# A change to a kernel

A Trainium2 kernel in raw Bass. Each change is traced through the code before it is run; then its result is given, and at the end why.

## The inputs

The reference program's inputs, by name, type and shape:

~~~text
L0_attn_x: float32 [4, 1024, 256]
L0_attn_Wq: float32 [256, 256]
L0_attn_Wk: float32 [256, 256]
L0_attn_Wv: float32 [256, 256]
L0_attn_Wf1: float32 [256, 32]
L0_attn_Wf2: float32 [32, 256]
L0_attn_Wbeta: float32 [256, 8]
L0_attn_Wog1: float32 [256, 32]
L0_attn_Wog2: float32 [32, 256]
L0_attn_norm_w: float32 [256]
L0_attn_Wo: float32 [256, 256]
L0_ffn_w1: float32 [8, 1024, 256]
L0_ffn_w2: float32 [8, 256, 512]
L0_ffn_router_w: float32 [8, 256]
~~~

## The kernel

This version passes the check below. Parts that the changes do not touch are left out, as marked.

~~~python
import numpy as np
from contextlib import ExitStack
import concourse.bass as bass
from concourse import mybir
F32 = mybir.dt.float32
I32 = mybir.dt.int32
U32 = mybir.dt.uint32
ALU = mybir.AluOpType
ACT = mybir.ActivationFunctionType
AX = mybir.AxisListType
P = 128
BATCH, SEQ, DIM = 4, 1024, 256
TOKENS = BATCH * SEQ
KCH = DIM // P
EXPERTS, INNER, TOPK = 8, 512, 2
# ... lines 16 to 30 left out
HEADS, HD = 8, 32
HQ = P // HD
CHAINS = (HEADS // HQ) * BATCH
RANK = 32
EPS = 1e-6
CT = 16
SUB = 2 * CT
UN = 16
PT = CT * UN
PASSES = SEQ // PT
GS = CT + 1
# ... lines 42 to 49 left out
FG = 2 * RANK + HEADS
def clear(nc, sems):
    nums = sorted(s.num for s in sems)
    starts = [n for i, n in enumerate(nums) if i == 0 or nums[i - 1] != n - 1]
    ends = [n for i, n in enumerate(nums) if i == len(nums) - 1 or nums[i + 1] != n + 1]
# ... lines 55 to 86 left out
    link(dve.scalar_tensor_tensor(out=tmp[:, :], in0=tmp[:, :], scalar=-0.5, in1=var[:, :], op0=ALU.mult, op1=ALU.mult))
    link(dve.scalar_tensor_tensor(out=root[:, :], in0=tmp[:, :], scalar=1.5, in1=root[:, :], op0=ALU.add, op1=ALU.mult))
class Routing:
    def __init__(self, lasting, sb, sem, banks, rw, ident, rows, slot_u):
        self.rw, self.ident = rw, ident
# ... lines 92 to 94 left out
        self.mean, self.var, self.rstd, self.dm = (sb(n, [P, GT]) for n in ("mean", "var", "rstd", "dm"))
        self.prob, self.rank, self.both, self.slot, self.pick = (
            sb(n, [P, GT, EXPERTS]) for n in ("prob", "rank", "both", "slot", "pick"))
# ... lines 98 to 102 left out
        (self.s_stat, self.s_var, self.s_ln, self.s_std, self.s_xn, self.s_tr, self.s_xt, self.s_gate, self.s_sub, self.s_exp,
         self.s_both, self.s_cnt, self.s_rows, self.s_own) = (
            sem("r_" + n) for n in "stat var ln std xn tr xt gate sub exp both cnt rows own".split())
# ... lines 106 to 123 left out
    def link(self, dve, ins):
        self.links += 1
        ins.then_inc(self.s_own, 1)
        dve.wait_ge(self.s_own, self.links)
    def stats_vector(self, dve, x, i):
        dve.bn_stats(self.stats[:, i, :], x[:, i, :]).then_inc(self.s_stat, 1)
    def moments_vector(self, dve, g):
        r = self
        def link(ins):
            r.link(dve, ins)
# ... lines 134 to 140 left out
        dve.scalar_tensor_tensor(out=r.var[:, :], in0=r.dm[:, :], scalar=0.25, in1=r.var[:, :],
                                 op0=ALU.mult, op1=ALU.add).then_inc(r.s_var, 1)
    def norm_vector(self, dve, g, x):
# ... lines 144 to 146 left out
        for i in range(GT):
            dve.tensor_scalar(r.rows[b][:, i, 0:DIM], x[:, i, :], r.mean[:, i:i + 1], r.rstd[:, i:i + 1],
                              ALU.subtract, ALU.mult).then_inc(r.s_xn, 1)
    def logits_vector(self, dve, g):
# ... lines 151 to 154 left out
        dve.tensor_tensor(r.prob[:, :, :], logits, r.tmax[:, :].unsqueeze(2).to_broadcast([P, GT, EXPERTS]), ALU.subtract).then_inc(r.s_sub, 1)
    def choose_vector(self, dve, g, meanwhile=None):
        r, b = self, g % len(self.rows)
        cube3, big = [P, GT, EXPERTS], [P, GT, EXPERTS, EXPERTS]
        def link(ins):
            r.link(dve, ins)
# ... lines 161 to 172 left out
        link(dve.tensor_reduce(r.rank[:, :, :], cube(r.beats), AX.X, ALU.add))
        dve.tensor_scalar(r.both[:, :, :], r.rank[:, :, :], float(TOPK), None, ALU.is_lt).then_inc(r.s_both, 1)
        for c in range(TOPK):
            i = dve.tensor_scalar(r.sel[:, c, :, :], r.rank[:, :, :], float(c), None, ALU.is_equal)
        link(i)
        for c in range(TOPK):
            link(dve.tensor_tensor(r.pick[:, :, :], r.sel[:, c, :, :], r.prob[:, :, :], ALU.mult))
            link(dve.tensor_reduce(r.wtop[:, c, :], r.pick[:, :, :], AX.X, ALU.add))
        link(dve.tensor_scalar(r.wtop[:, :, :], r.wtop[:, :, :], 0.5, None, ALU.mult))
        meta = [r.rows[b][:, :, DIM + i] for i in range(4)]
        dve.tensor_copy(meta[0], r.token)
        dve.tensor_tensor(meta[1], r.wtop[:, 0, :], r.wtop[:, 1, :], ALU.subtract)
        dve.tensor_copy(meta[2], r.wtop[:, 1, :])
        link(dve.tensor_tensor(r.pick[:, :, :], r.sel[:, 0, :, :], r.EXPERT.unsqueeze(1).to_broadcast(cube3), ALU.mult))
        link(dve.tensor_reduce(meta[3], r.pick[:, :, :], AX.X, ALU.add))
        link(dve.tensor_scalar(r.token, r.token, float(SEQ // GROUPS), None, ALU.add))
        if meanwhile is not None:
            meanwhile()
        dve.wait_ge(r.s_cnt, 2 * (g + 1))
        before = r.p_c[0][:, 0:GT * EXPERTS].rearrange("p (i e) -> p i e", e=EXPERTS)
        totals = r.p_c[1][:, 0:GT * EXPERTS].rearrange("p (i e) -> p e i", e=EXPERTS)
        for e in range(EXPERTS):
            i = dve.tensor_tensor_scan(r.upto[:, e, :], r.ones[:, 0:GT], totals[:, e, :], 0.0, ALU.mult, ALU.add)
        link(i)
        link(dve.tensor_tensor(r.slot[:, :, :], r.upto[:, :, :].rearrange("p e i -> p i e"), totals.rearrange("p e i -> p i e"), ALU.subtract))
        link(dve.tensor_tensor(r.slot[:, :, :], r.slot[:, :, :], before, ALU.add))
        link(dve.tensor_tensor(r.slot[:, :, :], r.slot[:, :, :], r.next[:, :].unsqueeze(1).to_broadcast(cube3), ALU.add))
        link(dve.tensor_tensor(r.next[:, :], r.next[:, :], r.upto[:, :, GT - 1], ALU.add))
        for c in range(TOPK):
            link(dve.tensor_tensor(r.pick[:, :, :], r.sel[:, c, :, :], r.slot[:, :, :], ALU.mult))
            link(dve.tensor_reduce(r.slot_f[:, c, :], r.pick[:, :, :], AX.X, ALU.add))
        dve.tensor_copy(r.slot_u[b][:, :, :], r.slot_f[:, :, :]).then_inc(r.s_rows, 1)
    def std_scalar(self, act, g):
        act.wait_ge(self.s_var, g + 1)
# ... lines 207 to 216 stand in the diff
            act.copy(r.xt[n % 2][:, :, :].rearrange("p k t -> p (k t)"), r.p_t[n % 2][:, 0:DIM]).then_inc(r.s_xt, 1)
    def choose_scalar(self, act, g):
# ... lines 219 to 225 stand in the diff
            pe.wait_ge(r.s_xt, n + 1)
            if i == 0 and g > 1:
                pe.wait_ge(r.s_sub, g - 1)
            for k in range(KCH):
                t = pe.matmul(r.p_g[g % 2][:, i * EXPERTS:(i + 1) * EXPERTS], r.xt[n % 2][:, k, :], r.rw[:, k, :], start=(k == 0), stop=(k == KCH - 1))
            t.then_inc(r.s_gate, 1)
        for i in range(GT):
            n = GT * g + i
            pe.wait_ge(r.s_xn, n + 1)
            if n >= 2:
                pe.wait_ge(r.s_xt, n - 1)
            for k in range(KCH):
                t = pe.transpose(r.p_t[n % 2][:, k * P:(k + 1) * P], r.rows[b][:, i, k * P:(k + 1) * P], r.ident[:, :])
# ... lines 239 to 244 stand in the diff
        pe.wait_ge(r.s_both, g + 1)
        if g > 0:
            pe.wait_ge(r.s_rows, g)
        flat = r.both[:, :, :].rearrange("p i e -> p (i e)")
        pe.matmul(r.p_c[0][:, 0:GT * EXPERTS], r.lower[:, :], flat, start=True, stop=True).then_inc(r.s_cnt, 1)
        pe.matmul(r.p_c[1][:, 0:GT * EXPERTS], r.ones[:, :], flat, start=True, stop=True).then_inc(r.s_cnt, 1)
def scatter(pool, rows, slot_u, xs, s_scat):
# ... lines 252 to 254 left out
class Table:
# ... lines 256 to 260 left out
    def empty(self, pool, rows, part):
        pool.memset(rows[:, :], 0.0).then_inc(self.s_zero, 1)
        pool.wait_ge(self.s_zero, 1)
        pool.tensor_scalar(rows[:, DIM:DIM + 1], part, float(TOKENS), None, ALU.add)
        pool.memset(rows[:, XW - 1:XW], -1.0).then_inc(self.s_zero, 1)
    def vector(self, dve, r, tb):
        t = self
        need = tb("need", [P, EXPERTS, TOKENS // P])
        cnt, ntile, tend, room = (tb(n, [P, EXPERTS]) for n in ("cnt", "ntile", "tend", "room"))
        done, tile_f = tb("done", [P, SLOTS, EXPERTS]), tb("tile_f", [P, SLOTS])
        def link(ins):
            r.link(dve, ins)
        dve.tensor_copy(t.tail[:, :], r.next[0:1, :]).then_inc(t.s_tail, 1)
        big = [P, EXPERTS, TOKENS // P]
        link(dve.tensor_tensor(cnt[:, :], r.next[:, :], r.FIRST, ALU.subtract))
        link(dve.tensor_tensor(need[:, :, :], cnt[:, :].unsqueeze(2).to_broadcast(big), r.STEPS.unsqueeze(1).to_broadcast(big), ALU.is_gt))
        link(dve.tensor_reduce(ntile[:, :], need[:, :, :], AX.X, ALU.add))
# ... lines 278 to 297 left out
def ffn_first(nc, tag, x_in, x1, a, xs, pool_sems):
    with ExitStack() as ctx:
# ... lines 300 to 305 left out
        psum = [ctx.enter_context(nc.psum_tensor(f"{tag}_bank{i}", [P, 512], F32)) for i in range(8)]
        ident, rw = sb("ident", [P, P]), sb("rw", [P, KCH, EXPERTS])
        wts = Weights(sb, sem)
        table = Table(sb, sem)
        with ExitStack() as rctx:
            def rb(name, shape, dt=F32):
                return sb(name, shape, dt, rctx)
            s_cst, s_init, s_copy = sem("cst"), sem("init"), sem("copy")
# ... lines 314 to 317 left out
            r = Routing(lasting, rb, sem, psum, rw, ident, [rb(f"rows{i}", [P, GT, XW]) for i in range(GROUPS)],
                        [rb(f"slot_u{i}", [P, TOPK, GT], U32) for i in range(GROUPS)])
            with nc.Block() as block:
                @block.sync
                def _(sp):
                    for g in range(GROUPS):
                        for b in range(BATCH):
                            sp.dma_start(x[g][:, 2 * b:2 * b + 2, :], x_in[b * SEQ + g * PT:b * SEQ + (g + 1) * PT, :].rearrange("(i p) d -> p i d", p=P)).then_inc(s_x[g], 16)
                        if g == 0:
                            sp.dma_start(ident[:, :], a["ident"]).then_inc(s_cst, 16)
                            sp.dma_start(rw[:, :, :], a["rwt"]).then_inc(s_cst, 16)
                            Routing.load(sp, lasting, a, s_cst)
                    for g in range(GROUPS):
                        sp.wait_ge(s_x[g], 16 * BATCH)
# ... lines 332 to 338 left out
                    sp.wait_ge(s_copy, 16 * BATCH * GROUPS)
                @block.vector
                def _(dve):
                    dve.wait_ge(s_cst, 16 * 6)
                    r.link(dve, Routing.start(dve, lasting))
                    for g in range(GROUPS + 1):
                        if g < GROUPS:
                            dve.wait_ge(s_x[g], 16 * BATCH)
# ... lines 347 to 382 left out
        experts(nc, ctx, sb, sem, psum, a, ident, table, wts, READY, xs, x1, pool_sems)
        clear(nc, sems)
def ffn_second(nc, tag, a, table, x2, out, xs, pool_sems):
    with ExitStack() as ctx:
# ... lines 387 to 392 left out
        psum = [ctx.enter_context(nc.psum_tensor(f"{tag}_bank{i}", [P, 512], F32)) for i in range(8)]
        ident, s_copy = sb("ident", [P, P]), sem("copy")
# ... lines 395 to 400 left out
        experts(nc, ctx, sb, sem, psum, a, ident, table, Weights(sb, sem), 0, xs, x2, pool_sems, copy_out)
        clear(nc, sems)
class Weights:
# ... lines 404 to 406 left out
    def load(self, sp, a, which):
        for e in which:
            if e > 0:
                sp.wait_ge(self.s, 32 * e)
            sp.dma_start(self.w1[:, e * 2048:(e + 1) * 2048].rearrange("p (k f) -> p k f", k=KCH), a["w1t"][e]).then_inc(self.s, 16)
# ... lines 412 to 414 left out
def experts(nc, ctx, sb, sem, psum, a, ident, table, wts, loaded, xs, total, pool_sems, finish=None):
# ... lines 416 to 420 left out
    first, weight, place_f = ([sb(f"{n}{i}", [P, 1]) for i in range(2)] for n in ("first", "weight", "place_f"))
    s_out = [pool_sems["out0"], pool_sems["out1"]]
# ... lines 423 to 428 left out
    s_xT, s_xTs, s_first, s_place, s_wt = sem("xT"), sem("xTs"), sem("first"), sem("place"), sem("wt")
    s_g, s_u, s_silu, s_act = sem("g"), sem("u"), sem("silu"), sem("act")
    s_now = [sem("gate_now"), sem("up_now")]
    s_y, s_ys, s_go, s_id = sem("y"), sem("ys"), sem("go"), sem("id")
    def early(m):
        return isinstance(m, int) and m < 2
    def fetch(eng, copy, m, b, half):
# ... lines 436 to 438 left out
        copy(half_now[half][b][:, :, :], src.rearrange("p e k f -> p (e k) f")).then_inc(s_now[half], 1)
    with nc.Block() as block:
        @block.sync
        def _(sp):
# ... lines 443 to 448 left out
            sp.dma_start(ident[:, :], a["ident"]).then_inc(s_id, 16)
# ... lines 450 to 462 left out
            if finish is not None:
                for b in range(2):
                    sp.wait_ge(s_out[b], 16 * (PAIRS + 1 - b))
                finish(sp)
        @block.tensor
        def _(pe):
# ... lines 469 to 475 left out
            def up(m, b, half):
                pe.wait_ge(s_now[half], m + 1)
# ... lines 478 to 487 left out
                t.then_inc(s_g if half == 0 else s_u, 1)
            def down(m, b, e):
# ... lines 490 to 496 left out
                t.then_inc(s_y, 1)
# ... lines 498 to 518 left out
        def _(act):
            def step(m, b, last=False):
# ... lines 521 to 523 left out
                act.copy(rowsT[b][:, :], p_x[b]).then_inc(s_xTs, 1)
                act.wait_ge(s_g, m + 1)
                if not early(m):
                    act.wait_ge(s_y, m - 1)
# ... lines 528 to 538 left out
        def _(dve):
            def meta(m, j, b):
# ... lines 541 to 543 left out
                dve.tensor_tensor(first[b][:, :], rows[b][:, DIM + 3:DIM + 4], table.tab_f[:, bass.ds(m, 1)], ALU.is_equal).then_inc(s_first, 1)
                dve.tensor_copy(place_f[b][:, :], rows[b][:, DIM:DIM + 1]).then_inc(s_place, 1)
                dve.wait_ge(s_first, m + 1)
                dve.scalar_tensor_tensor(out=weight[b][:, :], in0=first[b][:, :], scalar=rows[b][:, DIM + 1:DIM + 2], in1=rows[b][:, DIM + 2:DIM + 3],
                                         op0=ALU.mult, op1=ALU.add).then_inc(s_wt, 1)
            def weigh(m, j, b):
                dve.wait_ge(s_y, m + 1)
                if not early(m):
                    dve.wait_ge(s_out[b], 16 * j)
# ... lines 553 to 578 left out
        def _(pool):
            def step(m, j, b):
                pool.wait_ge(s_ys, m + 1)
                if not (isinstance(m, int) and m == 0):
                    pool.wait_ge(s_out[1 - b], 16 * j if b == 0 else 16 * j + 16)
                pool.sem_inc(s_go, 1)
                pool.indirect_dma_start(total, bass.IndirectOffsetOnAxis(ap=place[b][:, 0:1], axis=0), yout[b][:, :], None,
                                        compute_op=ALU.add).then_inc(s_out[b], 16)
# ... lines 587 to 592 left out
            for b in range(2):
                pool.wait_ge(s_out[b], 16 * (PAIRS + 1 - b))
# ... lines 595 to 608 left out
def attn(nc, x1, x2, xs, w, f_scr, table, pool_sems):
    cst = w
    with ExitStack() as ctx:
# ... lines 612 to 614 left out
        psum = [ctx.enter_context(nc.psum_tensor(f"at_bank{i}", [P, 512], F32)) for i in range(2)]
# ... lines 616 to 618 left out
        wq, wk, wv, wo = (last(n, [P, KCH, DIM]) for n in ("wq", "wk", "wv", "wo"))
        nw, rw = last("nw", [P, KCH]), last("rw", [P, KCH, EXPERTS])
        wcat = last("wcat", [P, KCH, FG])
        wrank = last("wrank", [P, DIM])
        ident, headsum, headcol = last("ident", [P, P]), last("headsum", [P, P]), last("headcol", [P, HD])
        epsk, eps4 = last("epsk", [P, 1]), last("eps4", [P, 1])
        mask = last("mask", [P, UN * GS])
        lasting = Routing.lasting(last, cst)
        k, v, gt = (last(n, [P, CHAINS, PT]) for n in ("k", "v", "gt"))
# ... lines 628 to 630 left out
        lf = ek
        fg = last("fg", [FG, BATCH * PT])
        kept_rows, kept_slots = last("kept_rows", [P, GT, XW]), last("kept_slots", [P, TOPK, GT], U32)
        xT = gt[:, :, :].rearrange("p (k c) t -> p k (c t)", k=KCH)
        S = last("S", [P, CHAINS, HD])
# ... lines 636 to 640 left out
        first_rows = {n: begin.enter_context(nc.sbuf_tensor(f"begin_{n}", [P, BATCH * PT // P, DIM], F32)) for n in ("xa", "ya")}
        first_rows["stats"] = begin.enter_context(nc.sbuf_tensor("begin_stats", [P, BATCH * PT // P, 6], F32))
        with nc.Block() as block:
            @block.sync
            def _(sp):
                for b in range(BATCH):
                    sp.dma_start(first_rows["xa"][:, 2 * b:2 * b + 2, :], token_rows(x1, b * SEQ, PT // P)).then_inc(s_x[b // 2], 16)
                for dst, src in ((wq, "wq"), (wk, "wk"), (wv, "wv"), (wo, "wo"), (wcat, "wcat"), (rw, "rwt")):
                    sp.dma_start(dst[:, :, :], w[src]).then_inc(s_w, 16)
                sp.dma_start(wrank[0:RANK, :], w["wf2"]).then_inc(s_w, 16)
                sp.dma_start(wrank[RANK:2 * RANK, :], w["wog2"]).then_inc(s_w, 16)
                sp.dma_start(wrank[2 * RANK:FG, :], cst["negsel"]).then_inc(s_w, 16)
# ... lines 653 to 658 left out
            def _(dve):
# ... lines 660 to 666 left out
                xa, stats = first_rows["xa"], first_rows["stats"]
                for h in range(2):
                    dve.wait_ge(s_x[h], 16 * BATCH // 2)
                    for i in range(h * BATCH * PT // P // 2, (h + 1) * BATCH * PT // P // 2):
                        dve.bn_stats(stats[:, i, :], xa[:, i, :]).then_inc(s_stat, 1)
# ... lines 672 to 684 left out
        def routing(sb, sem, banks):
            return Routing(lasting, sb, sem, banks, rw, ident, [kept_rows], [kept_slots])
# ... lines 687 to 693 left out
                b["xa"], b["ya"] = (sb(n, [P, BATCH * PT // P, DIM], at=z) for n in ("xa", "ya"))
                b["stats"] = sb("stats", [P, BATCH * PT // P, 6], at=z)
        def one(tag, s, nxt):
            scope, sb, sem, sems = emission(tag)
            with scope:
                b = fetched(sem)
                decays_and_triangles(nc, sb, sem, psum, s, env)
                with ExitStack() as z:
                    rows(sb, z, b, nxt is not None)
# ... lines 703 to 714 left out
QUARTERS = [(g, c) for g in range(2) for c in range(2)]
def both(t, g, c):
    return t[:, g * BATCH + 2 * c:g * BATCH + 2 * c + 2, :].rearrange("p c t -> p (c t)")
def between(nc, sb, sem, psum, prev, nxt, env, z, routing):
    (x2, xs, wq, wk, wo, wcat, wrank, ident, headsum, epsk, eps4, k, q, kb, gt, xT, fg, lf, table, pool_sems) = (
        env[n] for n in ("x2 xs wq wk wo wcat wrank ident headsum epsk eps4 k q kb gt xT fg lf table pool_sems").split())
    o, xr, xa, ya, stats = (z[n] for n in ("o", "xr", "xa", "ya", "stats"))
    ends, begins = prev is not None, nxt is not None
    NT = BATCH * PT // P
    JOBS = [(t, w, g, c) for t, w in ((k, wk), (q, wq)) for g, c in QUARTERS]
    SQUARES = [psum[i] for i in (3, 2, 0, 1)]
    def rows(t, n, b, first=0):
        return t[bass.ds(first + b * SEQ + n * PT, PT), :].rearrange("(i p) d -> p i d", p=P)
    with ExitStack() as scope:
# ... lines 729 to 736 stand in the diff
        s_fg, s_fgc, s_bt, s_beta = sem("fg"), sem("fgc"), sem("bt"), sem("beta")
        s_mm, s_ev, s_lv, s_rv = sem("mm"), sem("ev"), sem("lv"), sem("rv")
        s_y, s_sqy, s_ssy, s_ly, s_ry, s_yn, s_wo, s_out = (sem("y" + n) for n in ("y", "sq", "ss", "l", "r", "n", "wo", "out"))
        s_f, s_a, s_e, s_l, s_lf, s_zero = (sem(n) for n in ("f", "a", "e", "l", "lf", "lz"))
        s_sq, s_ss, s_n1, s_n2, s_kn, s_bb, s_kb = (sem(n) for n in ("sq", "ss", "n1", "n2", "kn", "bb", "kb"))
        r = None
        if ends:
            r = routing(lambda n, sh, dt=F32: sb("r_" + n, sh, dt, at=scope), sem, [psum[0], psum[1]] + [psum[3][:, i * P:(i + 1) * P] for i in range(4)])
            if not begins:
                empty = tb("empty", [P, XW])
        with nc.Block() as block:
            @block.sync
            def _(sp):
                stores = 0
                if ends:
                    for b in range(BATCH):
                        sp.wait_ge(s_out, 2 * b + 2)
                        sp.dma_start(rows(x2, prev, b), xr[:, 2 * b:2 * b + 2, :]).then_inc(s_st, 16)
                        stores += 16
                if not begins:
                    table.tails(sp, empty, xs, s_st)
                    stores += 16 * EXPERTS
                if stores:
                    sp.wait_ge(s_st, stores)
            @block.gpsimd
            def _(pool):
# ... lines 763 to 771 stand in the diff
                        pool.tensor_tensor(sqk[j][:, :], both(k, g, c), both(k, g, c), ALU.mult).then_inc(s_sq, 1)
                if ends:
                    if not begins:
                        table.empty(pool, empty, r.part[:, 0:1])
                        pool.wait_ge(r.s_rows, 1)
                        scatter(pool, r.rows[0], r.slot_u[0], xs, pool_sems["scat"])
                        pool.wait_ge(pool_sems["scat"], (PASSES + 1) * (16 * TOPK * GT))
            @block.tensor
            def _(pe):
                def job(j):
                    t, w, g, c = JOBS[j]
                    if j >= 3:
                        pe.wait_ge(s_ev, j - 2)
                    for kc in range(KCH):
# ... lines 786 to 811 stand in the diff
                        for kc in range(KCH):
# ... lines 813 to 826 stand in the diff
                if ends:
                    r.count_tensor(pe, 0)
                if begins:
                    for j in range(4, 8):
                        job(j)
                    for j in range(4):
                        pe.wait_ge(s_sq, j + 1)
                        pe.wait_ge(s_ev, min(j + 5, 8))
                        if j == 0 and ends:
                            pe.wait_ge(r.s_rows, 1)
                        pe.matmul(SQUARES[j][:, :], headsum[:, :], sqk[j][:, :], start=True, stop=True).then_inc(s_ss, 1)
                    pe.wait_ge(s_beta, 1)
                    for j, (g, c) in enumerate(QUARTERS):
                        pe.wait_ge(s_lf, j + 1)
                        pe.matmul(psum[4 + j][:, :], wrank[2 * RANK:FG, g * P:(g + 1) * P], fg[2 * RANK:FG, c * 512:(c + 1) * 512],
                                  start=True, stop=True).then_inc(s_bb, 1)
            @block.scalar
            def _(act):
                def job(j):
                    t, w, g, c = JOBS[j]
                    act.wait_ge(s_mm, j + 1)
                    act.activation(both(t, g, c), psum[j % 3][:, :], ACT.Silu).then_inc(s_ev, 1)
                def turn(i):
# ... lines 850 to 892 stand in the diff
                    for j in range(4):
                        act.wait_ge(s_e, j + 1)
                        act.activation(lg[j][:, :], lg[j][:, :], ACT.Ln, bias=1.0).then_inc(s_l, 1)
                    act.preload_act_table_set("silu_and_others")
                    for j in range(4):
                        job(j)
                    act.wait_ge(s_fgc, 2)
                    act.activation(fg[2 * RANK:FG, :], fg[2 * RANK:FG, :], ACT.Tanh, scale=0.5).then_inc(s_bt, 1)
# ... lines 901 to 903 left out
                    for first in (0, 2):
                        two = range(first, first + 2)
                        for j in two:
# ... lines 907 to 909 left out
                            act.activation(rn[j % 2][:, :], SQUARES[j][:, :], ACT.Ln, bias=epsk[:, 0:1]).then_inc(s_n1, 1)
                        for j in two:
                            act.wait_ge(s_n1, j + 1)
                            act.activation(rn[j % 2][:, :], rn[j % 2][:, :], ACT.Exp, scale=-0.5).then_inc(s_n2, 1)
            @block.vector
            def _(dve):
                n = [0]
                def link(ins):
# ... lines 918 to 932 stand in the diff
                    dve.tensor_tensor(dm[:, :], dm[:, :], dm[:, :], ALU.mult)
                    dve.tensor_scalar(mean[:, :], mean[:, :], 0.5, None, ALU.mult)
# ... lines 935 to 953 stand in the diff
                            dve.wait_ge(s_wo, i + 1)
                            dve.tensor_tensor(xr[:, i, :], xr[:, i, :], psum[2 + i % 2][:, 0:DIM], ALU.add).then_inc(s_out, 1)
                        if i > 0:
                            dve.wait_ge(s_out, i)
# ... lines 958 to 963 stand in the diff
                    for j in range(4):
                        log_f(j)
                if begins:
                    dve.wait_ge(s_bt, 1)
                    dve.tensor_scalar(fg[2 * RANK:FG, :], fg[2 * RANK:FG, :], 1.0, None, ALU.add).then_inc(s_beta, 1)
                    for j, (g, c) in enumerate(QUARTERS):
                        dve.wait_ge(s_n2, j + 1)
                        dve.tensor_tensor(both(k, g, c), both(k, g, c), rn[j % 2][:, :], ALU.mult).then_inc(s_kn, 1)
                        dve.wait_ge(s_kn, j + 1)
                        dve.wait_ge(s_bb, j + 1)
                        dve.tensor_tensor(both(kb, g, c), both(k, g, c), psum[4 + j][:, :], ALU.mult).then_inc(s_kb, 1)
                if ends and not begins:
                    table.vector(dve, r, tb)
def decays_and_triangles(nc, sb, sem, psum, s, env):
    (k, q, kb, qb, lf, eg, ek, mask, headcol, f_scr) = (
        env[n] for n in "k q kb qb lf eg ek mask headcol f_scr".split())
    HALVES = CHAINS // 2
    with ExitStack() as outer:
# ... lines 982 to 992 left out
        with ExitStack() as scope:
            def tb(name, shape):
                return sb(name, shape, at=scope)
            gs = [tb(f"gs{i}", [P, UN, GS]) for i in range(2)]
# ... lines 997 to 1009 left out
            s_pm, s_gx, s_gs, s_d, s_f = sem("pm"), sem("gx"), sem("gs"), sem("sub"), sem("fd")
# ... lines 1011 to 1032 left out
            with nc.Block() as block:
                @block.vector
                def _(dve):
                    def decay(n):
                        b, c = n % 2, chain(n)
                        if n < 2:
                            dve.tensor_copy(pmask[b], mask[:, 0:HG]).then_inc(s_pm, 1)
                            dve.wait_ge(s_pm, n + 1)
                        else:
                            dve.wait_ge(s_gs, n - 1)
                            dve.wait_ge(s_d, n - 1)
                        for half in range(2):
                            x = slice(half * HG, half * HG + HG)
                            i = dve.tensor_tensor_scan(psum[b][:, x], pmask[b], lf[:, c, x], 0.0, ALU.mult, ALU.add)
                        i.then_inc(s_gx, 1)
                    def differences(n):
# ... lines 1049 to 1055 left out
                        dve.wait_ge(s_f, n + 1)
                        dve.tensor_tensor(ek[:, c, :].rearrange("p (u s) -> p u s", s=GS),
                                          gs[b][:, :, CT:GS].to_broadcast([P, UN, GS]), gx[b], ALU.subtract).then_inc(s_d, 1)
# ... lines 1059 to 1090 left out
                def _(pool):
                    def two(t, c):
                        return t[:, c, :].rearrange("p (n r) -> p n r", r=2)
                    for n in range(CHAINS):
# ... lines 1095 to 1098 left out
                        both = qb[:, :, c, :].rearrange("p a (n r) -> p n a r", r=2)
                        late2 = late[:, :, :].rearrange("p a n -> p n a")
                        NB = PT // 2
                        pool.wait_ge(s_f, n + 1)
# ... lines 1103 to 1118 left out
                def _(act):
                    def factor(n):
# ... lines 1121 to 1123 left out
                        act.activation(fd[b][:, :].rearrange("p (u t) -> p u t", t=CT),
                                       lf[:, c, :].rearrange("p (u s) -> p u s", s=GS)[:, :, 1:GS], ACT.Exp).then_inc(s_f, 1)
                    def sums(n):
# ... lines 1127 to 1131 left out
                        act.copy(gs[b][:, :, :], gx[b]).then_inc(s_gs, 1)
                    def whole(n):
                        act.wait_ge(s_gs, n + 1)
                        act.activation(eg[:, chain(n), :], gs[n % 2][:, :, :].rearrange("p u s -> p (u s)"), ACT.Exp).then_inc(s_eg, 1)
# ... lines 1136 to 1146 left out
                    def top(n, half):
                        j = n // 2
                        act.wait_ge(s_At, 2 * j + half + 1)
# ... lines 1150 to 1152 left out
                    def evac(n):
                        b, c = n % 2, chain(n)
                        for half in range(2):
                            act.wait_ge(s_A, 2 * n + half + 1)
                            act.copy(a_sb[:, c * UN + half * UN // 2:c * UN + (half + 1) * UN // 2, :].rearrange("p u x -> p (u x)"),
                                     A[half][:, 0:UN // 2 * PAIR * RW]).then_inc(s_Ae, 1)
# ... lines 1159 to 1163 left out
                        act.copy(fsum[b][:, :], p_f[:, 0:UN // 4 * FE]).then_inc(s_tse, 1)
# ... lines 1165 to 1183 left out
                def _(pe):
# ... lines 1185 to 1192 left out
                    def top(n, half):
                        j = n // 2
                        if 2 * j + half >= 1:
                            pe.wait_ge(s_Ate, 2 * j + half)
                        pe.sem_inc(s_go, 1)
                        tiles(A_top, UN // 2 * half, left_top[j % 2], right_top[j % 2]).then_inc(s_At, 1)
                    for n in range(CHAINS):
                        b = n % 2
                        pe.wait_ge(s_low, n + 1)
                        for half in range(2):
                            if n >= 1:
                                pe.wait_ge(s_Ae, 2 * n - 1 + half)
                            pe.sem_inc(s_go, 1)
                            tiles(A[half], UN // 2 * half, left[b], right[b]).then_inc(s_A, 1)
# ... lines 1207 to 1219 left out
                def _(sp):
                    for n in range(CHAINS):
# ... lines 1222 to 1224 left out
                        for x in range(4):
                            sp.dma_start(f_scr[chain(n), :, x * UN // 4 * FE:(x + 1) * UN // 4 * FE],
                                         fsum[n % 2][x * HD:x * HD + HQ, :]).then_inc(s_tst[n % 2], 16)
        invert(nc, outer, sb, sem, psum, s, env, a_sb, a_top, tk, s_tk, regroup)
def pass_rows(t, n, b, first=0):
    return t[bass.ds(first + b * SEQ + n * PT, PT), :].rearrange("(i p) d -> p i d", p=P)
def invert(nc, scope, sb, sem, psum, s, env, a_sb, a_top, tk, s_tk, regroup):
    ident, ta, mask, xT, fg, wv, wrank, v, gt = (env[n] for n in "ident ta mask xT fg wv wrank v gt".split())
    def tb(name, shape):
        return sb(name, shape, at=scope)
# ... lines 1235 to 1318 left out
    with nc.Block() as block:
# ... lines 1320 to 1362 left out
        def _(act):
            def zeros(shape):
                return bass.AP(tensor=mask, offset=0, ap=[[UN * GS, P]] + [[0, n] for n in shape])
            def rest():
                for m in (1,) + SIZES:
                    blocks = HQ * SUB // (2 * m)
                    dst = bass.AP(tensor=tm, offset=m, ap=[[HQ * HS, P], [2 * m * (SUB + 1), blocks], [SUB, m], [1, m]])
                    act.copy(dst, zeros((blocks, m, m))).then_inc(s_zero, 1)
# ... lines 1371 to 1426 left out
def scan(nc, sb, sem, psum, s, env, z, nxt):
    k, q, kb, v, eg, ek, ta, S = (env[n] for n in "k q kb v eg ek ta S".split())
    o, xa, stats, s_pre, s_nxt = (z[n] for n in ("o", "xa", "stats", "pre", "nxt"))
    NT = BATCH * PT // P
# ... lines 1431 to 1433 left out
    with ExitStack() as scope:
        def tb(name, shape):
            return sb(name, shape, at=scope)
# ... lines 1437 to 1451 left out
        with nc.Block() as block:
# ... lines 1453 to 1462 left out
            def _(pool):
                for i in range(2):
                    pool.memset(vi[i][:, :, :, 0:1], 0.0).then_inc(s_pad, 1)
                def stage(u, b, first):
# ... lines 1467 to 1473 left out
                    ends = kd[b][:, :, :].rearrange("p c (t r) -> p c t r", r=2)
# ... lines 1475 to 1553 left out
            def _(dve):
                def turn(u, b):
                    dve.wait_ge(s_kd, u + 1)
                    dve.transpose(ar[b][:, :, CT:KQ], kd[b][:, :, :]).then_inc(s_kr, 1)
# ... lines 1558 to 1641 left out
~~~

## The check

Each version is built for the chip and then run in the instruction-level simulator with its race detector on. The run must end, and the outputs must be finite and agree with the reference within bounds. A version can fail by a data race, a semaphore race, a deadlock, NaN or inf, wrong values, a read of memory that it has not written, or a refusal by the build. The simulator fills memory that was never written with NaN and refuses most reads of bytes that still belong to an earlier tile.

## Change 1, to the kernel above

~~~diff
--- before.py
+++ after.py
@@ -207,10 +207,12 @@
         act.activation(self.rstd[:, :], self.var[:, :], ACT.Ln).then_inc(self.s_ln, 1)
         act.wait_ge(self.s_ln, g + 1)
         act.activation(self.rstd[:, :], self.rstd[:, :], ACT.Exp, scale=-0.5).then_inc(self.s_std, 1)
-    def turn_scalar(self, act, g):
+    def turn_scalar(self, act, g, also=None):
         r = self
         for i in range(GT):
             n = GT * g + i
+            if also is not None:
+                also(i)
             act.wait_ge(r.s_tr, n + 1)
             if n >= 2:
                 act.wait_ge(r.s_gate, n - 1)
@@ -219,7 +221,7 @@
         r = self
         act.wait_ge(r.s_sub, g + 1)
         act.activation(r.prob[:, :, :], r.prob[:, :, :], ACT.Exp).then_inc(r.s_exp, 1)
-    def gate_tensor(self, pe, g):
+    def gate_tensor(self, pe, g, also=None):
         r, b = self, g % len(self.rows)
         def gate(i):
             n = GT * g + i
@@ -239,6 +241,8 @@
             t.then_inc(r.s_tr, 1)
             if i > 0:
                 gate(i - 1)
+            if also is not None:
+                also(i)
         gate(GT - 1)
     def count_tensor(self, pe, g):
         r = self
@@ -729,8 +733,8 @@
         def tb(name, shape, dt=F32):
             return sb(name, shape, dt, at=scope)
         mean, var, rstd, dm = (tb(n, [P, NT]) for n in ("mean", "var", "rstd", "dm"))
-        sqy, ry, rn = ([tb(f"{n}{i}", [P, 512]) for i in range(2)] for n in ("sqy", "ry", "rn"))
-        sqk, lg = ([tb(f"{n}{i}", [P, 512]) for i in range(4)] for n in ("sqk", "lg"))
+        rn = [tb(f"rn{i}", [P, 512]) for i in range(2)]
+        sqy, ry, sqk, lg = ([tb(f"{n}{i}", [P, 512]) for i in range(4)] for n in ("sqy", "ry", "sqk", "lg"))
         xn = ya
         s_st = sem("st")
         s_var, s_std, s_xn, s_dve, s_tr, s_xt = (sem(n) for n in ("var", "std", "xn", "dve", "tr", "xt"))
@@ -763,9 +767,7 @@
                 if ends:
                     for j, (g, c) in enumerate(QUARTERS):
                         pool.wait_ge(s_y, j + 1)
-                        if j >= 2:
-                            pool.wait_ge(s_ssy, j - 1)
-                        pool.tensor_tensor(sqy[j % 2][:, :], both(o, g, c), both(o, g, c), ALU.mult).then_inc(s_sqy, 1)
+                        pool.tensor_tensor(sqy[j][:, :], both(o, g, c), both(o, g, c), ALU.mult).then_inc(s_sqy, 1)
                 if begins:
                     for j, (g, c) in enumerate(QUARTERS):
                         pool.wait_ge(s_ev, j + 1)
@@ -786,26 +788,37 @@
                         i = pe.matmul(psum[j % 3][:, :], w[:, kc, g * P:(g + 1) * P], xT[:, kc, c * 512:(c + 1) * 512],
                                       start=(kc == 0), stop=(kc == KCH - 1))
                     i.then_inc(s_mm, 1)
-                for j in range(4):
+                def turn(i):
+                    pe.wait_ge(s_xn, i + 1)
+                    if i >= 2:
+                        pe.wait_ge(s_xt, i - 1)
+                    for c in range(KCH):
+                        t = pe.transpose(psum[i % 2][:, c * P:(c + 1) * P], xn[:, i, c * P:(c + 1) * P], ident[:, :])
+                    t.then_inc(s_tr, 1)
+                def output(i):
+                    b, half = i // 2, i % 2
+                    if i >= 2:
+                        pe.wait_ge(s_out, i - 1)
+                    for g in range(2):
+                        t = pe.matmul(psum[2 + i % 2][:, 0:DIM], o[:, g * BATCH + b, half * P:(half + 1) * P], wo[:, g, :], start=(g == 0), stop=(g == 1))
+                    t.then_inc(s_wo, 1)
+                def forget(j):
+                    g, c = QUARTERS[j]
+                    pe.wait_ge(s_fgc, c + 1)
                     if ends:
+                        pe.wait_ge(s_ly, j + 1)
+                    pe.matmul(psum[4 + j][:, :], wrank[0:RANK, g * P:(g + 1) * P], fg[0:RANK, c * 512:(c + 1) * 512],
+                              start=True, stop=True).then_inc(s_f, 1)
+                if ends:
+                    for j in range(4):
                         pe.wait_ge(s_sqy, j + 1)
-                        pe.matmul(psum[4 + j][:, :], headsum[:, :], sqy[j % 2][:, :], start=True, stop=True).then_inc(s_ssy, 1)
-                    for i in range(2 * j, 2 * j + 2) if begins else ():
-                        pe.wait_ge(s_xn, i + 1)
-                        if i >= 2:
-                            pe.wait_ge(s_xt, i - 1)
-                        for c in range(KCH):
-                            t = pe.transpose(psum[i % 2][:, c * P:(c + 1) * P], xn[:, i, c * P:(c + 1) * P], ident[:, :])
-                        t.then_inc(s_tr, 1)
-                if ends:
+                        pe.matmul(psum[4 + j][:, :], headsum[:, :], sqy[j][:, :], start=True, stop=True).then_inc(s_ssy, 1)
                     pe.wait_ge(s_yn, 4)
-                    for i in range(NT):
-                        b, half = i // 2, i % 2
-                        if i >= 2:
-                            pe.wait_ge(s_out, i - 1)
-                        for g in range(2):
-                            t = pe.matmul(psum[2 + i % 2][:, 0:DIM], o[:, g * BATCH + b, half * P:(half + 1) * P], wo[:, g, :], start=(g == 0), stop=(g == 1))
-                        t.then_inc(s_wo, 1)
+                for i in range(NT):
+                    if ends:
+                        output(i)
+                    if begins:
+                        turn(i)
                 if begins:
                     pe.wait_ge(s_xt, NT)
                     for c in range(2):
@@ -813,14 +826,11 @@
                             t = pe.matmul(psum[c][0:FG, :], wcat[:, kc, :], xT[:, kc, c * 512:(c + 1) * 512],
                                           start=(kc == 0), stop=(kc == KCH - 1))
                         t.then_inc(s_fg, 1)
-                    pe.wait_ge(s_fgc, 2)
-                    for j, (g, c) in enumerate(QUARTERS):
-                        if ends:
-                            pe.wait_ge(s_ly, j + 1)
-                        pe.matmul(psum[4 + j][:, :], wrank[0:RANK, g * P:(g + 1) * P], fg[0:RANK, c * 512:(c + 1) * 512],
-                                  start=True, stop=True).then_inc(s_f, 1)
+                    if not ends:
+                        for j in range(4):
+                            forget(j)
                 if ends:
-                    r.gate_tensor(pe, 0)
+                    r.gate_tensor(pe, 0, (lambda i: forget(i // 2) if i % 2 == 0 else None) if begins else None)
                 if begins:
                     for j in range(4):
                         job(j)
@@ -850,43 +860,43 @@
                     act.wait_ge(s_tr, i + 1)
                     act.copy(xT[:, :, i * P:(i + 1) * P], psum[i % 2][:, 0:DIM].rearrange("p (k t) -> p k t", k=KCH)).then_inc(s_xt, 1)
                 act.preload_act_table_set("natural_log_exp_and_others")
-                if begins:
+                def root(j):
+                    act.wait_ge(s_ssy, j + 1)
+                    act.activation(ry[j][:, :], psum[4 + j][:, :], ACT.Ln, bias=eps4[:, 0:1], scale=1.0 / HD).then_inc(s_ly, 1)
+                    act.wait_ge(s_ly, j + 1)
+                    act.activation(ry[j][:, :], ry[j][:, :], ACT.Exp, scale=-0.5).then_inc(s_ry, 1)
+                def spread():
                     act.wait_ge(s_var, 1)
                     act.activation(rstd[:, :], var[:, :], ACT.Ln).then_inc(s_lv, 1)
                     act.wait_ge(s_lv, 1)
                     act.activation(rstd[:, :], rstd[:, :], ACT.Exp, scale=-0.5).then_inc(s_std, 1)
-                for j in range(4):
+                def decay(j):
+                    act.wait_ge(s_a, j + 1)
+                    act.activation(lg[j][:, :], lg[j][:, :], ACT.Exp, scale=-1.0).then_inc(s_e, 1)
+                if ends:
+                    root(0)
+                    root(1)
+                if begins:
+                    spread()
+                if ends:
+                    root(2)
+                    root(3)
+                if begins:
                     if ends:
-                        act.wait_ge(s_ssy, j + 1)
-                        if j >= 2:
-                            act.wait_ge(s_yn, j - 1)
-                        act.activation(ry[j % 2][:, :], psum[4 + j][:, :], ACT.Ln, bias=eps4[:, 0:1], scale=1.0 / HD).then_inc(s_ly, 1)
-                    if begins:
-                        if ends and j == 0:
-                            act.wait_ge(s_y, 4)
-                        turn(2 * j)
-                    if ends:
-                        act.wait_ge(s_ly, j + 1)
-                        act.activation(ry[j % 2][:, :], ry[j % 2][:, :], ACT.Exp, scale=-0.5).then_inc(s_ry, 1)
-                    if begins:
-                        turn(2 * j + 1)
-                if begins:
-                    act.wait_ge(s_fg, 1)
-                    act.copy(fg[:, 0:512], psum[0][0:FG, :]).then_inc(s_fgc, 1)
+                        act.wait_ge(s_y, 4)
+                    for i in range(NT):
+                        turn(i)
                 if ends:
                     r.std_scalar(act, 0)
                 if begins:
-                    act.wait_ge(s_fg, 2)
-                    act.copy(fg[:, 512:1024], psum[1][0:FG, :]).then_inc(s_fgc, 1)
-                    for j in range(4):
-                        act.wait_ge(s_f, j + 1)
-                        act.activation(lg[j][:, :], psum[4 + j][:, :], ACT.Abs).then_inc(s_a, 1)
+                    for c in range(2):
+                        act.wait_ge(s_fg, c + 1)
+                        act.copy(fg[:, c * 512:(c + 1) * 512], psum[c][0:FG, :]).then_inc(s_fgc, 1)
                 if ends:
-                    r.turn_scalar(act, 0)
+                    r.turn_scalar(act, 0, (lambda i: decay(i // 2 - 2) if i in (4, 6) else None) if begins else None)
                 if begins:
-                    for j in range(4):
-                        act.wait_ge(s_a, j + 1)
-                        act.activation(lg[j][:, :], lg[j][:, :], ACT.Exp, scale=-1.0).then_inc(s_e, 1)
+                    for j in range(2 if ends else 0, 4):
+                        decay(j)
                 if ends:
                     r.choose_scalar(act, 0)
                 if begins:
@@ -918,15 +928,20 @@
                     n[0] += 1
                     ins.then_inc(s_dve, 1)
                     dve.wait_ge(s_dve, n[0])
+                def steps(j):
+                    g, c = QUARTERS[j]
+                    return lf[:, g * BATCH + 2 * c:g * BATCH + 2 * c + 2, :].rearrange("p c (u s) -> p (c u) s", s=GS)[:, :, 1:GS]
                 def log_f(j):
+                    dve.wait_ge(s_l, j + 1)
+                    dve.tensor_tensor(steps(j), steps(j), lg[j][:, :].rearrange("p (u t) -> p u t", t=CT), ALU.subtract).then_inc(s_lf, 1)
+                def gated(g, c):
+                    dve.scalar_tensor_tensor(out=both(o, g, c), in0=both(gt, g, c), scalar=1.0, in1=both(o, g, c),
+                                             op0=ALU.add, op1=ALU.mult).then_inc(s_y, 1)
+                def even(j):
                     g, c = QUARTERS[j]
-                    dve.wait_ge(s_l, j + 1)
-                    dve.scalar_tensor_tensor(
-                        out=lf[:, g * BATCH + 2 * c:g * BATCH + 2 * c + 2, :].rearrange("p c (u s) -> p (c u) s", s=GS)[:, :, 1:GS],
-                        in0=psum[4 + j][:, :].rearrange("p (u t) -> p u t", t=CT), scalar=0.0,
-                        in1=lg[j][:, :].rearrange("p (u t) -> p u t", t=CT), op0=ALU.min, op1=ALU.subtract).then_inc(s_lf, 1)
-                if begins:
-                    dve.memset(lf[:, :, :].rearrange("p c (u s) -> p (c u) s", s=GS)[:, :, 0:1], 0.0)
+                    dve.wait_ge(s_ry, j + 1)
+                    dve.tensor_tensor(both(o, g, c), both(o, g, c), ry[j][:, :], ALU.mult).then_inc(s_yn, 1)
+                def variance():
                     dve.tensor_tensor(mean[:, :], stats[:, :, 1], stats[:, :, 4], ALU.add)
                     dve.tensor_tensor(dm[:, :], stats[:, :, 1], stats[:, :, 4], ALU.subtract)
                     link(dve.tensor_tensor(var[:, :], stats[:, :, 2], stats[:, :, 5], ALU.add))
@@ -935,19 +950,36 @@
                     link(dve.tensor_scalar(var[:, :], var[:, :], 1.0 / DIM, LN_EPS, ALU.mult, ALU.add))
                     dve.scalar_tensor_tensor(out=var[:, :], in0=dm[:, :], scalar=0.25, in1=var[:, :],
                                              op0=ALU.mult, op1=ALU.add).then_inc(s_var, 1)
+                def normal(first, count):
+                    for i in range(first, first + count):
+                        dve.tensor_scalar(xn[:, i, :], xa[:, i, :], mean[:, i:i + 1], rstd[:, i:i + 1],
+                                          ALU.subtract, ALU.mult).then_inc(s_xn, 1)
+                def magnitude(j):
+                    dve.wait_ge(s_f, j + 1)
+                    rank = psum[4 + j][:, :].rearrange("p (u t) -> p u t", t=CT)
+                    link(dve.tensor_scalar(steps(j), rank, 0.0, None, ALU.min))
+                    dve.scalar_tensor_tensor(out=lg[j][:, :].rearrange("p (u t) -> p u t", t=CT), in0=steps(j), scalar=-2.0, in1=rank,
+                                             op0=ALU.mult, op1=ALU.add).then_inc(s_a, 1)
                 if ends:
                     for g, c in QUARTERS:
-                        dve.scalar_tensor_tensor(out=both(o, g, c), in0=both(gt, g, c), scalar=1.0, in1=both(o, g, c), op0=ALU.add, op1=ALU.mult).then_inc(s_y, 1)
+                        gated(g, c)
+                if begins:
+                    variance()
+                if ends:
+                    even(0)
+                    even(1)
                 if begins:
                     dve.wait_ge(s_std, 1)
                     refine(dve, link, rstd, var, dm)
-                    for i in range(NT):
-                        dve.tensor_scalar(xn[:, i, :], xa[:, i, :], mean[:, i:i + 1], rstd[:, i:i + 1],
-                                          ALU.subtract, ALU.mult).then_inc(s_xn, 1)
+                    normal(0, 3)
                 if ends:
-                    for j, (g, c) in enumerate(QUARTERS):
-                        dve.wait_ge(s_ry, j + 1)
-                        dve.tensor_tensor(both(o, g, c), both(o, g, c), ry[j % 2][:, :], ALU.mult).then_inc(s_yn, 1)
+                    even(2)
+                if begins:
+                    normal(3, 2)
+                if ends:
+                    even(3)
+                if begins:
+                    normal(5, 3)
                 if ends:
                     for i in range(NT + 1):
                         if i < NT:
@@ -958,6 +990,11 @@
                             r.stats_vector(dve, xr, i - 1)
                     r.moments_vector(dve, 0)
                     r.norm_vector(dve, 0, xr)
+                if begins:
+                    dve.memset(lf[:, :, :].rearrange("p c (u s) -> p (c u) s", s=GS)[:, :, 0:1], 0.0)
+                    for j in range(4):
+                        magnitude(j)
+                if ends:
                     r.logits_vector(dve, 0)
                     r.choose_vector(dve, 0, (lambda: [log_f(j) for j in range(4)]) if begins else None)
                 else:
~~~

### Trace

1. The diff in order.
 - `turn_scalar` and `gate_tensor` gain an `also(i)` hook. In `turn_scalar` it runs before the wait on `r.s_tr`. In `gate_tensor` it runs after the transposes of i and `gate(i - 1)`.
 - `sqy` and `ry` go from 2 to 4 buffers of [P, 512].
 - Pool squares into `sqy[j]` without its wait on `s_ssy`.
 - PE: four headsum matmuls (banks 4 to 7), `output(i)`/`turn(i)` interleaved (banks 2, 3 and 0, 1), the `fg` matmuls (banks 0, 1), and `forget(j)` (banks 4 to 7) passed into `gate_tensor` when both `ends` and `begins` hold.
 - ACT: `root`, `spread`, `turn` and `decay` reordered. The first `fg` copy now follows `r.std_scalar`, and the Abs is gone.
 - DVE: `variance`, `even`, `normal` interleaved. `magnitude` is new, and the `lf` memset moves after `norm_vector`.

2. Square buffers. The removed waits protected `sqy[j % 2]` and `ry[j % 2]` from reuse. With index j over 0..3 and four buffers each, every buffer is written once by its producer per call, so the waits have no work left. Growth is 4 x 2048 = 8192 bytes per partition. The other allocations are partly left out, so no total can be formed.

3. Start of the middle case (`ends` and `begins`), checked for a cycle.
 - DVE does four `gated`, then `variance` (`s_var` 1), then `even(0)` on `s_ry` 1.
 - Pool squares on `s_y` j+1. PE sums on `s_sqy` j+1. ACT `root(0)`, `root(1)` need `s_ssy` 1 and 2.
 - `spread` needs `s_var` 1, already issued on DVE before `even(0)`.
 - `root(2)`, `root(3)` need only `s_ssy` 3 and 4.
 - PE's `s_yn` 4 needs `even(3)`, which needs `s_ry` 4 and `normal(0, 3)`, `normal(3, 2)`. Those need only `s_std` and refine.
 No cycle appears here.

4. Interleaved outputs. For i=0, `output(0)` writes bank 2 and `turn(0)` writes bank 0 after `s_xn` 1. For i=2, `output(2)` waits `s_out` 1 and `turn(2)` waits `s_xt` 1. For i=7 the waits are `s_out` 6 and `s_xt` 6. DVE finishes its eight `normal` operations before the first `s_wo` wait, and ACT turns need only `s_tr`. `xT` is a view of `gt`; `act.wait_ge(s_y, 4)` before the turns covers DVE's reads of `gt`.

5. `magnitude(j)`. `steps = min(x, 0)`, then `lg = -2*steps + x`: for x=-3 it is 3, for x=3 it is 3, so it equals |x|. The first result is linked before the second reads it. Each instruction has at most one PSUM tensor input, which is what the Trainium skill's PSUM page requires of VectorE. `log_f` subtracts `lg` after `s_l`, giving min(x,0) - ln(1+exp(-|x|)). The memset touches column 0 of each group and `steps` columns 1 to 16, so they are disjoint. The later `s_bb` matmul into bank 4+j waits `s_lf` j+1, which follows the DVE read of that bank.

6. Late cycle check. ACT at i=4 runs `decay(0)`, which needs `s_a` 1, `s_f` 1 and `forget(0)`, issued by PE after its i=0 transposes. At i=6 `decay(1)` needs `forget(1)`, issued at PE i=2. DVE's `magnitude(3)` needs `forget(3)` at PE i=6, whose transpose needs `r.s_xt` 5, given by ACT at i=4 after `decay(0)`. `logits_vector` follows. This runs through.

7. What did the removed `pe.wait_ge(s_fgc, 2)` guard? Before, it stood between the `fg` matmuls and `r.gate_tensor`. Besides ordering the read of `fg`, it told PE that ACT had finished
 `act.copy(fg[:, 0:512], psum[0][0:FG, :])` and the copy from `psum[1]`.
 Now PE goes from the `fg` matmuls into `gate_tensor` at i=0 with b=0: `pe.wait_ge(r.s_xn, 1)`, no `r.s_xt` wait as n < 2, then the transposes into `r.p_t[0][:, 0:256]`. Only afterwards does `also(0)` call `forget(0)` with `pe.wait_ge(s_fgc, 1)`.

8. Which bank is `p_t[0]`? The assignment line is left out. The call passes `[psum[0], psum[1]]` plus four slices `psum[3][:, i * P:(i + 1) * P]`, each 128 columns wide. `p_t` is used with 0:DIM = 256 columns, which no slice holds, and two of them are needed. So `p_t` is banks 0 and 1, exactly the banks holding the `fg` products.

9. Does `r.s_xn` 1 imply the `fg` copy by another route? It is raised by DVE in `norm_vector`, after the moments and the routing rstd. ACT's order is now turns, `r.std_scalar(act, 0)`, then `for c in range(2)` wait `s_fg` c+1 and copy from `psum[c]`. So even the ACT work that feeds DVE precedes the copies. Lines 144 to 146 of `norm_vector` are left out, but they are `Routing` code and `s_fgc` is a local of `between`; no printed path hands it to them. DVE's first `s_f` wait, the one that would imply `s_fgc`, is in `magnitude(0)`, after `norm_vector`. Nothing orders ACT's read of bank 0 with PE's transpose write.

10. Second bank. At i=1, `forget(0)` has waited only for `s_fgc` 1, because `QUARTERS[0]` has c=0. The transpose into `p_t[1]`, bank 1, needs only `r.s_xn` 2. The copy of `psum[1]` raises `s_fgc` 2, first awaited by `forget(1)` at i=2. The second copy is unordered too. The PSUM page of the Trainium skill says a TensorE write and a ScalarE read in the same bank and quadrant collide; the copy covers partitions 0 to FG-1 = 71, inside the transposes' 128.

11. Other cases. With `begins` only, `forget(0..3)` waits `s_fgc` 1 and 2 before `job(0)` rewrites bank 0, and no routing runs. With `ends` only there are no `fg` products. The gap exists only where both hold.

12. Weighing. No deadlock or arithmetic fault was found. The missing order of steps 7 to 10 holds in every middle call. ACT may well finish the copies in practice while DVE still refines, so values can come out right, but a race detector needs an ordering edge and finds none. The forecast is a data race on PSUM bank 0 between ACT's copy into `fg` and PE's first routing transpose, with bank 1 next.

Verdict before the run: it fails with a data race (chance of passing: 5 in 100).

### Result

The version failed with a data race.

~~~text
PsumBankConflict: PSUM bank conflict (core 0): PE WRITE(at_bank0) and the earlier Activation READ(at_bank0) both use PSUM bank 0, partitions 0-31, and nothing orders them: the earlier instruction is Activation instruction #582 and engine PE is only synchronized with Activation instructions through #581.
Prior Instruction I-5918 : ACT TensorCopy wait:S[pass_fg]>=1 out=[dt.float32@at_fg_set:[[1024, 72], [1, 512]]] in=[dt.float32@at_bank0_set:[[512, 72], [1, 512]]]  update:S[pass_fgc]++1
Current Instruction I-5762 :  PE Matmult wait:S[pass_r_xn]>=1 out=[dt.float32@at_bank0_set:[[512, 128], [1, 128]]] in=[dt.float32@at_ident_set:[[128, 128], [1, 128]], dt.float32@at_kept_rows_set:[[2080, 128], [1, 128]]] start_tensor_calc=True stop_tensor_calc=True is_transpose=True tile_size=(128, 128) tile_position=(0, 0) 
~~~

## Trying a fix

Steps 7 to 10 found this: Activation instruction #582 is the copy of at_bank0 into fg (s_fgc, logged pass_fgc), and the PE transpose of kept_rows waits only pass_r_xn>=1. PE needs both copies finished before `gate_tensor`; one wait for 2 covers banks 0 and 1.

~~~diff
--- before.py
+++ after.py
@@ -827,4 +827,5 @@
                                           start=(kc == 0), stop=(kc == KCH - 1))
                         t.then_inc(s_fg, 1)
+                    pe.wait_ge(s_fgc, 2)
                     if not ends:
                         for j in range(4):
~~~

With the wait, PE has seen both ACT copies before any routing transpose writes bank 0 or 1. No cycle follows: ACT reaches the copies after its turns and `std_scalar`, which need DVE moments over outputs already issued by PE. The interleaved `forget(j)` stays, its own wait now met. No space is added. The remaining risk is a fault in `magnitude` or in left-out lines that the first race hid. Chance of passing: 88 in 100.

The patched version passed the check.

The run confirms that the restored wait removes the race in the simulator; it was not run on a chip. It cures the fault with a real wait, slightly stricter than needed: the i=0 transposes need only `s_fgc` 1, and without `ends`, `forget(0)` could start at 1. That overlap is given up. A wait for 1 there and for 2 in the i=0 hook would be another place; no run tested it.

## Why change 1 failed

A wait on a reader guards every later write of the waiting engine to the bank against that read, not only the next use of the copied data. Before the change, `pe.wait_ge(s_fgc, 2)` ahead of `r.gate_tensor` served both.

A run on a chip can go wrong too: by the Trainium skill's PSUM page, a TensorE write and a ScalarE read of one bank and quadrant at once raise `PSUM_COLLISION` and can return wrong data. A transpose landing first would overwrite part of the `fg` product.

The trace in hindsight. The forecast was right, and step 7 decided it, with step 9 closing the other paths. Step 8 inferred `p_t` from the 256-column use because its assignment is left out; the message confirms bank 0 for `p_t[0]`. Step 9 relied on the left-out lines of `norm_vector` carrying no `s_fgc` order; the message confirms that for the first copy. Step 10's second conflict, on bank 1, is likely but no run showed it; the patched version excludes it, since PE waits for `s_fgc` 2 before `gate_tensor`. Step 2 is false where it says that every buffer is written once: ACT writes `ry[j]` twice, with Ln and then in place with Exp after its wait on `s_ly`. No buffer serves a second j, so its conclusion about the removed waits stands. Step 2 formed no space total; the build went through.

To carry over. When a wait is removed or moved later, list every bank or buffer whose reader that wait had covered, and check that the next write to each is still ordered after that reader.
